# A change to a kernel

A Trainium2 kernel in raw Bass. Each change is traced through the code before it is run; then its result is given, and at the end why.

## The inputs

The reference program's inputs, by name, type and shape:

~~~text
x: float32 [8, 512, 1024]
ctx_2048: float32 [8, 512, 1024]
g_xattn: float32 [1]
g_ffn: float32 [1]
L0_xattn_time_decay: float32 [1024]
L0_xattn_time_first: float32 [1024]
L0_ffn_conv_w: float32 [1024, 2]
L0_ffn_Wq: float32 [1024, 512]
L0_ffn_Wk: float32 [1024, 512]
L0_ffn_Wv: float32 [1024, 1024]
L0_ffn_Wg: float32 [1024, 1024]
L0_ffn_router_w: float32 [16, 64, 2]
L0_ffn_Wout: float32 [1024, 1024]
~~~

## The kernel

This version passes the check below. Parts that the changes do not touch are left out, as marked.

~~~python
from contextlib import ExitStack
import concourse.bass as bass
from concourse import mybir
F32 = mybir.dt.float32
F16 = mybir.dt.float16
BF16 = mybir.dt.bfloat16
ALU = mybir.AluOpType
ACT = mybir.ActivationFunctionType
AX_X = mybir.AxisListType.X
AMAX = bass.bass_isa.ReduceOp.max
P = 128
NB = 8
TT = P // NB
SEG = TT + 1
C = 1024
KC = C // P
HALF = C // 2
H = 16
DK = 32
DV = 64
HG = 4
NG = H // HG
EPS = 1e-5
SHIFT = 40.0
U_MAX = 87.0
TINY = 1e-30
LN_BOUND = float(C) ** 0.5
HEAD_BOUND = float(DV) ** 0.5
W_TOP = 2.0 ** 14
H_TOP = 2.0 ** 15
G_TOP = 2.0 ** 14
UNITS = ("q", "k", "v0", "v1", "g0", "g1", "o0", "o1")
UQ, UK, UV, UG, UO = 0, 1, 2, 4, 6
def flamingo_layer(nc, x, ctxt, g_xattn, g_ffn, decay_cols, first_cols, conv_cols, w_q, w_k, w_v, w_g,
                   router, w_out, identity, causal, cos_rows, sin_rows, count_rows, head_rows, out):
    T = x.shape[1]
    N = T // TT
    LOOPED = (N - 3) // 3 * 3
# ... lines 39 to 43 left out
    with ExitStack() as ctx:
        def sb(name, shape, dt=F32):
            return ctx.enter_context(nc.sbuf_tensor(name, shape, dt))
        def bank(name):
            return ctx.enter_context(nc.psum_tensor(name, [P, HALF], F32))
        def sem(name):
            return ctx.enter_context(nc.semaphore(name))
        w_hi = sb("w_hi", [P, len(UNITS), KC, HALF], F16)
        w_lo = sb("w_lo", [P, len(UNITS), KC, HALF], F16)
        x_ring = sb("x_ring", [P, 3, C])
        vx = sb("vx", [P, C])
        ek = sb("ek", [P, C])
# ... lines 56 to 77 left out
        causal_m = sb("causal_m", [P, P])
# ... lines 79 to 84 left out
        def col(n):
            at[0] += n
            return small[:, at[0] - n:at[0]]
        dk = col(KC)
        eu = col(KC)
        cw0, cw1 = col(KC), col(KC)
        mx = col(len(UNITS) + 1)
        sw = col(len(UNITS) + 1)
        inv = col(len(UNITS))
# ... lines 94 to 100 left out
        ve1, ve2 = col(1), col(1)
        rs1, rs2 = col(1), col(1)
        nm1, nm2 = col(1), col(1)
        nb1, nb2 = col(1), col(1)
        delta = col(H)
        sgn = col(H)
        pr = col(H)
        coef = col(H)
        ctmp = col(H)
        osum = col(H)
        ossq = col(H)
        ftmp = col(H)
        fac = col(H)
        gmx = col(1)
        grc = col(1)
        gsc = col(1)
        usc = col(2)
        carry_b = sb("carry_b", [P, KC * NB])
        carry_a = sb("carry_a", [P, KC * NB])
        ps_t = (bank("ps_t0"), bank("ps_t1"))
        ps_g = (bank("ps_g0"), bank("ps_g1"))
        ps_s = (bank("ps_s0"), bank("ps_s1"))
        ps_o = (bank("ps_o0"), bank("ps_o1"))
        s_const, s_w = sem("const_loaded"), [sem(f"weight_loaded{n}") for n in range(4)]
        s_x, s_vl, s_store = sem("x_loaded"), sem("v_loaded"), sem("out_stored")
        s_cwmax, s_wsum, s_wall, s_wsc, s_whi, s_wlo = (sem(n) for n in
            ("conv_bound", "wsum_done", "wbound_all", "wscale_done", "whi_done", "wlo_done"))
        s_router, s_base = sem("router_loaded"), sem("base_done")
        s_ca, s_cv, s_cp = sem("const_act"), sem("const_dve"), sem("const_pool")
        s_etp, s_evp, s_yp, s_xnp = sem("ek_transposed"), sem("ev_transposed"), sem("y_transposed"), sem("xn_transposed")
        s_qp, s_kp, s_vp, s_gp, s_up = sem("q_proj"), sem("k_proj"), sem("v_proj"), sem("g_proj"), sem("out_proj")
        s_qtp, s_ktp, s_gtp = sem("q_transposed"), sem("k_transposed"), sem("gated_transposed")
        s_cump, s_sp, s_op = sem("cum_matmul"), sem("scores_matmul"), sem("o_matmul")
        s_bn1, s_ag1, s_rs1, s_nb1, s_e, s_ev = (sem(n) for n in
            ("bn1", "aggr1", "rstd1", "nbias1", "ek_done", "ev_done"))
        s_sega, s_segb = sem("seg_den_copied"), sem("seg_num_copied")
        s_fda, s_fdb = sem("first_den"), sem("first_num")
        s_sca, s_scb, s_sva, s_svb = sem("scan_den"), sem("scan_num"), sem("save_den"), sem("save_num")
        s_den, s_num, s_rec, s_y, s_x2 = (sem(n) for n in
            ("den_done", "num_done", "recip_done", "y_done", "x2_done"))
        s_bn2, s_ag2, s_rs2, s_nb2, s_xn = (sem(n) for n in
            ("bn2", "aggr2", "rstd2", "nbias2", "xn_done"))
        s_z, s_z2, s_pre, s_h, s_hhi, s_hlo = (sem(n) for n in
# ... lines 144 to 147 left out
        s_vr, s_dl = sem("v_router"), sem("delta_done")
        s_sgn, s_sv, s_th, s_pr, s_cum, s_cf = (sem(n) for n in
            ("sign_done", "signed_v", "tanh_done", "prob_done", "cum_done", "coef_done"))
        s_sm = sem("dve_small")
        s_qb, s_p, s_ob, s_o = sem("q_block"), sem("probs_done"), sem("o_part"), sem("o_done")
        s_os, s_oc, s_sq, s_ss = sem("o_sum"), sem("o_centred"), sem("o_square"), sem("o_var")
        s_os2 = sem("o_mean")
# ... lines 155 to 161 left out
        flat = "p u k n -> p (u k n)"
        stage = (w_hi[:, UO:UO + 2, :, :].rearrange(flat).bitcast(F32),
                 w_lo[:, UO:UO + 2, :, :].rearrange(flat).bitcast(F32), work[:, 0, :], work[:, 1, :])
        def wait_lo(eng, u):
            eng.wait_ge(s_wlo, u + 1)
        def unit(w, u):
            return w[:, u, :, :].rearrange("p k n -> p (k n)")
        def seg4(lo, hi):
            return seg[:, :].rearrange("p (c b t) -> p c t b", c=KC, b=NB)[:, :, lo:hi, :]
        seg_rows = seg[:, :].rearrange("p (s t) -> p s t", t=SEG)
        def tok(ap):
            return ap.rearrange("p (c t b) -> p c t b", t=TT, b=NB)
        def per_chunk(cols, lo, hi, n):
            return cols[:, lo:hi].rearrange("p (c o) -> p c o", o=1).to_broadcast([P, hi - lo, n])
        def per_head(cols, lo, hi, n):
            return cols[:, lo:hi].rearrange("p (h o) -> p h o", o=1).to_broadcast([P, hi - lo, n])
        def by_head(ap, d):
            return ap.rearrange("p (h d) -> p h d", d=d)
        def after(eng, s, value):
            if not isinstance(value, int) or value > 0:
                eng.wait_ge(s, value)
        def pipeline(eng, step):
            step(0, 0, True, True, True, False)
            with eng.Fori(1, LOOPED + 1, 3) as i:
                for r in range(3):
                    step(i + r, (1 + r) % 3, True, True, True, True)
            for i in range(LOOPED + 1, N - 2):
                step(i, i % 3, True, True, True, True)
            step(N - 2, (N - 2) % 3, True, True, False, True)
            step(N - 1, (N - 1) % 3, True, False, False, True)
            step(N, N % 3, False, False, False, True)
# ... lines 193 to 207 left out
        def _(sp):
            def load_x(j, slot):
                sp.dma_start(x_ring[:, slot, :], x_t[bass.ds(j * TT, TT), :, :]).then_inc(s_x, 16)
            def load_v(j):
                sp.dma_start(vx[:, :], v_t[bass.ds(j * TT, TT), :, :]).then_inc(s_vl, 16)
            def load_unit(u):
                if u >= 4:
                    sp.wait_ge(s_whi, u - 3)
                    wait_lo(sp, u - 4)
                sp.dma_start(stage[u % 4].rearrange("p (k n) -> p k n", k=KC),
                             w_src[u].rearrange("(k p) n -> p k n", p=P)).then_inc(s_w[u % 4], 16)
            load_x(0, 0)
            load_v(0)
# ... lines 221 to 235 left out
            load_unit(5)
            sp.wait_ge(s_xnp, 2)
            load_v(1)
            load_unit(6)
            load_unit(7)
            sp.wait_ge(s_base, 1)
            def step(i, slot, main, nxt, nxt2, prev):
                if prev:
                    after(sp, s_fin, 2 * i)
                    sp.dma_start(out_t[bass.ds((i - 1) * TT, TT), :, :], x_ring[:, (slot + 2) % 3, :])\
                      .then_inc(s_store, 16)
                if nxt2:
                    after(sp, s_store, 16 * i)
                    load_x(i + 2, (slot + 2) % 3)
                    after(sp, s_xnp, 2 * (i + 2))
                    load_v(i + 2)
            pipeline(sp, step)
            sp.wait_ge(s_store, 16 * N)
        @block.tensor
        def _(pe):
            def transposes(dst, src, s):
                for n in range(4):
                    last = nc.tensor.transpose(dst[:, n * P:(n + 1) * P], src[:, n * P:(n + 1) * P], ident[:, :])
                last.then_inc(s, 1)
            def project(dst, a_hi, a_lo, u, s, part=None):
                for kc in range(KC) if part is None else range(part * KC // 2, (part + 1) * KC // 2):
                    hi, lo = (a[:, kc * P:(kc + 1) * P] for a in (a_hi, a_lo))
                    nc.tensor.matmul(dst[:, :], hi, w_hi[:, u, kc, :], start=(kc == 0), stop=False)
                    nc.tensor.matmul(dst[:, :], hi, w_lo[:, u, kc, :], start=False, stop=False)
                    last = nc.tensor.matmul(dst[:, :], lo, w_hi[:, u, kc, :], start=False, stop=(kc == KC - 1))
                if part != 0:
                    last.then_inc(s, 1)
            def unit_ready(i, u):
                if isinstance(i, int) and i == 0:
                    pe.wait_ge(s_whi, u + 1)
                    wait_lo(pe, u)
            def step(i, slot, main, nxt, nxt2, prev):
                n, p = i + 1, i - 1
                if main:
                    unit_ready(i, UQ)
                    after(pe, s_hlo, 2 * i + 1)
                    after(pe, s_sg, 2 * i - 1)
                    project(ps_g[0], h_hi, h_lo, UQ, s_qp, 0)
                if nxt:
                    for g in range(2):
                        after(pe, s_e, n + 1)
                        after(pe, s_z, 2 * n)
                        after(pe, s_z2, 2 * n)
                        transposes(ps_t[g], ek[:, g * HALF:(g + 1) * HALF], s_etp)
                if main:
                    after(pe, s_hlo, 2 * (i + 1))
                    project(ps_g[0], h_hi, h_lo, UQ, s_qp, 1)
                    unit_ready(i, UK)
                    after(pe, s_sg, 2 * i)
                    project(ps_g[1], h_hi, h_lo, UK, s_kp, 0)
                if nxt:
                    for g in range(2):
                        after(pe, s_ev, n + 1)
                        after(pe, s_fda, 2 * n + g + 1)
                        transposes(ps_t[g], vx[:, g * HALF:(g + 1) * HALF], s_evp)
                if main:
                    project(ps_g[1], h_hi, h_lo, UK, s_kp, 1)
                    unit_ready(i, UV)
                    after(pe, s_q, i + 1)
                    project(ps_g[0], h_hi, h_lo, UV, s_vp)
                    for g in range(2):
                        after(pe, (s_rq, s_rk)[g], i + 1)
                        if nxt:
                            after(pe, s_fdb, 2 * n + g + 1)
                        elif g == 0:
                            after(pe, s_z, 2 * (i + 1))
                            after(pe, s_z2, 2 * (i + 1))
                        transposes(ps_t[g], (rot_q, rot_k)[g], (s_qtp, s_ktp)[g])
                    unit_ready(i, UV + 1)
                    after(pe, s_k, i + 1)
                    project(ps_g[1], h_hi, h_lo, UV + 1, s_vp, 0)
                if prev:
                    for g in range(2):
                        after(pe, s_gt, p + 1)
                        if main:
                            after(pe, (s_qt, s_kt)[g], i + 1)
                        else:
                            after(pe, s_gtlo, 2 * p)
                        transposes(ps_t[g], o_sb[:, g * HALF:(g + 1) * HALF], s_gtp)
                if main:
                    project(ps_g[1], h_hi, h_lo, UV + 1, s_vp, 1)
                if prev:
                    for g in range(2):
                        if main:
                            after(pe, s_vc, 2 * i + g + 1)
                        else:
                            after(pe, s_sg, 2 * p + g + 1)
                        for part in range(2):
                            if g == 0:
                                after(pe, s_gtlo, 2 * p + part + 1)
                            project(ps_g[g], gt_hi, gt_lo, UO + g, s_up, part)
                            if nxt and (g, part) == (0, 1):
                                y_transposes(n, p, prev)
                elif nxt:
                    y_transposes(n, p, prev)
                if main:
                    after(pe, s_sgn, i + 1)
                    after(pe, s_p, 4 * i)
                    nc.tensor.matmul(ps_s[0][:, 0:H], causal_m[:, :], sgn, start=True, stop=True)\
                      .then_inc(s_cump, 1)
                if nxt:
                    for g in range(2):
                        after(pe, s_xn, n + 1)
                        after(pe, s_x2, 2 * n + g + 1)
                        transposes(ps_t[g], vx[:, g * HALF:(g + 1) * HALF], s_xnp)
                if main:
                    for g in range(2):
                        unit_ready(i, UG + g)
                        if prev:
                            after(pe, s_fin, 2 * p + g + 1)
                        else:
                            after(pe, s_vc, 2 * i + g + 1)
                        for part in range(2):
                            project(ps_g[g], h_hi, h_lo, UG + g, s_gp, part)
                            if (g, part) == (0, 0):
                                scores(i, 0)
                                scores(i, 1)
                            elif (g, part) != (1, 1):
                                values(i, g)
                                scores(i, g + 2)
                    values(i, 2)
                    values(i, 3)
            def y_transposes(n, p, prev):
                for g in range(2):
                    after(pe, s_y, 2 * n + g + 1)
                    after(pe, s_fdb, 2 * n + g + 1)
                    if prev:
                        after(pe, s_gtlo, 2 * p + g + 1)
                    elif not isinstance(n, int) or n >= 1:
                        after(pe, (s_qt, s_kt)[g], n)
                    transposes(ps_t[g], fb[:, g * HALF:(g + 1) * HALF], s_yp)
            def scores(i, g):
                after(pe, s_qb, 4 * i + g + 1)
                after(pe, s_kt, i + 1)
                after(pe, s_p, 4 * i + g - 1)
                if g == 0:
                    after(pe, s_cum, i + 1)
                nc.tensor.matmul(ps_s[g % 2][:, :], k_sb[:, g * P:(g + 1) * P], q_blk[g % 2],
                                 start=True, stop=True).then_inc(s_sp, 1)
            def values(i, g):
                after(pe, s_p, 4 * i + g + 1)
                after(pe, s_sv, i + 1)
                after(pe, s_o, 4 * i + g - 1)
                for h in range(HG):
                    last = nc.tensor.matmul(ps_o[g % 2][:, h * P:(h + 1) * P], probs[g % 2][:, h * P:(h + 1) * P],
                                            v2[:, g * HG + h, :, :].rearrange("p s d -> p (s d)"),
                                            start=True, stop=True)
                last.then_inc(s_op, 1)
            pe.wait_ge(s_const, 16 * 7)
            step(-1, 2, False, True, True, False)
            pipeline(pe, step)
        @block.scalar
        def _(act):
            A = nc.scalar.activation
            act.wait_ge(s_const, 16 * 7)
            A(dk, dk, ACT.Exp).then_inc(s_ca, 1)
            act.wait_ge(s_ca, 1)
            A(dk, dk, ACT.Exp, scale=-1.0).then_inc(s_ca, 1)
            act.wait_ge(s_cv, 9)
            A(eu, eu, ACT.Exp).then_inc(s_ca, 1)
            A(tg, tg, ACT.Tanh).then_inc(s_ca, 1)
            A(delta[:, 0:KC], cw0, ACT.Abs).then_inc(s_ca, 1)
            A(sgn[:, 0:KC], cw1, ACT.Abs).then_inc(s_ca, 1)
            def bound_unit(u):
                act.wait_ge(s_w[u % 4], 16 * (u // 4 + 1))
                if u >= UO:
                    wait_lo(act, UG)
                A(unit(w_hi, u).bitcast(BF16), stage[u % 4], ACT.Abs, accum_out=mx[:, u:u + 1]).then_inc(s_wsum, 1)
            def split_unit(u):
                act.wait_ge(s_wsc, u + 1)
                A(unit(w_hi, u), stage[u % 4], ACT.Copy, scale=sw[:, u:u + 1]).then_inc(s_whi, 1)
            def exp_k(j, slot):
                act.wait_ge(s_nb1, j + 1)
                after(act, s_etp, 2 * j)
                A(ek[:, :], x_ring[:, slot, :], ACT.Exp, scale=rs1, bias=nb1).then_inc(s_e, 1)
            def fill_segments(j, ps_sem, carry, saved, free, free_at, done):
                after(act, free, free_at)
                after(act, saved, j)
                A(seg_rows[:, :, 0], carry[:, :], ACT.Copy).then_inc(done, 1)
                for g in range(2):
                    act.wait_ge(ps_sem, 2 * j + g + 1)
                    A(seg4(1, SEG)[:, g * 4:(g + 1) * 4, :, :], tok(ps_t[g][:, :]), ACT.Copy).then_inc(done, 1)
            def step(i, slot, main, nxt, nxt2, prev):
                n, p = i + 1, i - 1
                if nxt:
                    fill_denominator(n)
                if prev:
                    after(act, s_oc, p + 1)
                    after(act, s_sp, 4 * (p + 1))
                    A(squares, o_sb, ACT.Square).then_inc(s_sq, 1)
                if main:
                    if isinstance(i, int) and i == 0:
                        wait_lo(act, UO)
                        wait_lo(act, UO + 1)
                    act.wait_ge(s_qp, i + 1)
                    after(act, s_qb, 4 * i)
                    A(q_sb, ps_g[0][:, :], ACT.Silu, scale=inv[:, UQ:UQ + 1]).then_inc(s_q, 1)
                    if nxt:
                        fill_numerator(n)
                    act.wait_ge(s_kp, i + 1)
                    after(act, s_sp, 4 * i)
                    A(k_sb, ps_g[1][:, :], ACT.Copy, scale=inv[:, UK:UK + 1]).then_inc(s_k, 1)
                elif nxt:
                    fill_numerator(n)
                if main:
                    copy_v(i, 0)
                    act.wait_ge(s_qtp, i + 1)
                    A(q_sb, ps_t[0][:, :], ACT.Copy).then_inc(s_qt, 1)
                    act.wait_ge(s_ktp, i + 1)
                    A(k_sb, ps_t[1][:, :], ACT.Copy).then_inc(s_kt, 1)
                if prev:
                    for g in range(2):
                        act.wait_ge(s_gtp, 2 * p + g + 1)
                        act.wait_ge(s_ss, p + 1)
                        A(gt_hi[:, g * HALF:(g + 1) * HALF], ps_t[g][:, :], ACT.Copy).then_inc(s_gthi, 1)
                if main:
                    copy_v(i, 1)
                    act.wait_ge(s_dl, 2 * (i + 1))
                    after(act, s_cf, i)
                    A(pr, delta, ACT.Abs).then_inc(s_th, 1)
                    act.wait_ge(s_th, 2 * i + 1)
                    A(pr, pr, ACT.Tanh, scale=0.5).then_inc(s_th, 1)
                if nxt:
                    normed_x(n, (slot + 1) % 3)
                if main:
                    silu_gate(i, 0)
                if nxt:
                    silu_h(n)
                    split_h(n, 0)
                if main:
                    silu_gate(i, 1)
                if nxt:
                    split_h(n, 1)
                if nxt2:
                    exp_k(i + 2, (slot + 2) % 3)
            def fill_denominator(n):
                fill_segments(n, s_etp, carry_b, s_sva, s_pre, n, s_sega)
            def normed_x(n, slot):
                act.wait_ge(s_nb2, n + 1)
                act.wait_ge(s_evp, 2 * n + 2)
                A(vx[:, :], x_ring[:, slot, :], ACT.Identity, scale=rs2, bias=nb2).then_inc(s_xn, 1)
            def silu_h(n):
                act.wait_ge(s_pre, n + 1)
                A(fa[:, :], fa[:, :], ACT.Silu).then_inc(s_h, 1)
            def split_h(n, g):
                act.wait_ge(s_h, n + 1)
                after(act, s_gp, 2 * n)
                A(h_hi[:, g * HALF:(g + 1) * HALF], fa[:, g * HALF:(g + 1) * HALF], ACT.Copy,
                  scale=sw[:, len(UNITS):len(UNITS) + 1]).then_inc(s_hhi, 1)
            def fill_numerator(n):
                act.wait_ge(s_sva, n + 1)
                fill_segments(n, s_evp, carry_a, s_svb, s_den, n + 1, s_segb)
            def silu_gate(i, g):
                act.wait_ge(s_gp, 2 * i + g + 1)
                after(act, s_og, i)
                after(act, s_gm, i)
                A(sg[:, g * HALF:(g + 1) * HALF], ps_g[g][:, :], ACT.Silu,
                  scale=inv[:, UG + g:UG + g + 1]).then_inc(s_sg, 1)
            def copy_v(i, g):
                act.wait_ge(s_vp, 2 * i + g + 1)
                after(act, s_op, 4 * i)
                A(v2[:, g * 8:(g + 1) * 8, 0, :], by_head(ps_g[g][:, :], DV), ACT.Copy,
                  scale=inv[:, UV + g:UV + g + 1]).then_inc(s_vc, 1)
            exp_k(0, 0)
            fill_denominator(0)
            bound_unit(0)
            fill_numerator(0)
            bound_unit(1)
            split_unit(0)
            bound_unit(2)
            split_unit(1)
            bound_unit(3)
            split_unit(2)
            normed_x(0, 0)
            bound_unit(4)
            split_unit(3)
            silu_h(0)
            split_h(0, 0)
            split_h(0, 1)
            split_unit(4)
            bound_unit(5)
            split_unit(5)
            exp_k(1, 1)
            bound_unit(6)
            split_unit(6)
            bound_unit(7)
            split_unit(7)
            pipeline(act, step)
        @block.vector
        def _(dve):
            V = nc.vector
            U = len(UNITS)
            def scale_of(u, top, count):
                dve.wait_ge(s_wall, count)
                V.tensor_scalar(mx[:, u:u + 1], mx[:, u:u + 1], TINY, None, ALU.max).then_inc(s_sm, 1)
                dve.wait_ge(s_sm, 3 * count - 2)
                V.reciprocal(sw[:, u:u + 1], mx[:, u:u + 1]).then_inc(s_sm, 1)
                dve.wait_ge(s_sm, 3 * count - 1)
                V.tensor_scalar(sw[:, u:u + 1], sw[:, u:u + 1], top, None, ALU.mult).then_inc(s_sm, 1)
                dve.wait_ge(s_sm, 3 * count)
            def set_scale(u):
                scale_of(u, W_TOP, u + 2)
                V.tensor_scalar(inv[:, u:u + 1], mx[:, u:u + 1], mx[:, U:U + 1],
                                LN_BOUND / (W_TOP * H_TOP), ALU.mult, ALU.mult).then_inc(s_wsc, 1)
            def lo_unit(u):
                dve.wait_ge(s_whi, u + 1)
                if u >= UO:
                    wait_lo(dve, UG + 1)
                V.scalar_tensor_tensor(unit(w_lo, u), stage[u % 4], sw[:, u:u + 1], unit(w_hi, u),
                                       ALU.mult, ALU.subtract).then_inc(s_wlo, 1)
            def norm_stats(j, src, st, mv, s_bn, s_ag):
                after(dve, s_ag, j)
                for g in range(2):
                    last = V.bn_stats(st[:, 6 * g:6 * g + 6], src[:, g * HALF:(g + 1) * HALF])
                last.then_inc(s_bn, 1)
                dve.wait_ge(s_cv, 8)
                dve.wait_ge(s_bn, j + 1)
                V.bn_aggr(mv, st).then_inc(s_ag, 1)
            def recurrence_terms(n, done, dst, first):
                for g in range(2):
                    dve.wait_ge(done, 3 * n + g + 2)
                    V.tensor_tensor(dst[:, g * HALF:(g + 1) * HALF].rearrange("p (c n) -> p c n", n=P),
                                    ps_t[g][:, :].rearrange("p (c n) -> p c n", n=P),
                                    per_chunk(eu, 4 * g, 4 * g + 4, P), ALU.mult).then_inc(first, 1)
            def scan(n, scanned, carry, saved):
                V.tensor_tensor_scan(seg[:, :], decay[:, :], seg[:, :], 0.0, ALU.mult, ALU.add).then_inc(scanned, 1)
                dve.wait_ge(scanned, n + 1)
                V.tensor_copy(carry[:, :], seg_rows[:, :, TT]).then_inc(saved, 1)
                if isinstance(n, int) and n == 0:
                    V.tensor_copy(seg_rows[:, :, 0], seg_rows[:, :, 1]).then_inc(s_y0, 1)
                    dve.wait_ge(s_y0, 1 if carry is carry_b else 2)
            def add_state(dst, done):
                V.tensor_tensor(tok(dst), tok(dst), seg4(0, TT), ALU.add).then_inc(done, 1)
            def step(i, slot, main, nxt, nxt2, prev):
                n, p = i + 1, i - 1
                o_h = by_head(o_sb, DV)
                if prev:
                    dve.wait_ge(s_o, 4 * (p + 1))
                    after(dve, s_oc, p)
                    V.tensor_reduce(osum, o_h, AX_X, ALU.add).then_inc(s_os, 1)
                    dve.wait_ge(s_os, p + 1)
                    V.tensor_scalar(osum, osum, 1.0 / DV, None, ALU.mult).then_inc(s_os2, 1)
# ... lines 583 to 586 left out
                if prev:
                    dve.wait_ge(s_sq, p + 1)
                    V.tensor_reduce(ossq, by_head(squares, DV), AX_X, ALU.add).then_inc(s_ss, 1)
                if nxt:
                    denominator_add(n)
# ... lines 592 to 614 left out
                if main:
                    for g in range(2):
                        dve.wait_ge(s_vr, 2 * i + g + 1)
                        V.tensor_reduce(delta[:, g * 8:(g + 1) * 8], by_head(tmp[:, g * HALF:(g + 1) * HALF], DV),
                                        AX_X, ALU.add).then_inc(s_dl, 1)
                    dve.wait_ge(s_dl, 2 * (i + 1))
                    after(dve, s_sv, i)
                    V.tensor_scalar(sgn, delta, 0.0, 2.0, ALU.is_ge, ALU.mult).then_inc(s_ob, 1)
                    dve.wait_ge(s_ob, 5 * i + 1)
                    V.tensor_scalar(sgn, sgn, -1.0, None, ALU.add).then_inc(s_sgn, 1)
                if nxt:
                    residual(n, (slot + 1) % 3)
# ... lines 627 to 629 left out
                if main:
                    dve.wait_ge(s_cump, i + 1)
                    after(dve, s_cf, i)
                    V.tensor_tensor(ctmp, ps_s[0][:, 0:H], sgn, ALU.mult).then_inc(s_cum, 1)
                    dve.wait_ge(s_cum, i + 1)
                    V.tensor_scalar(ctmp, ctmp, cnt_c[:, :], None, ALU.add).then_inc(s_pr, 1)
# ... lines 636 to 667 left out
                if main:
                    head_out(i, 2)
                    head_out(i, 3)
            def final(p, g, slot):
                part = slice(g * HALF, (g + 1) * HALF)
                dve.wait_ge(s_up, 2 * p + g + 1)
                V.scalar_tensor_tensor(x_ring[:, slot, part], ps_g[g][:, :], usc[:, g:g + 1], x_ring[:, slot, part],
                                       ALU.mult, ALU.add).then_inc(s_fin, 1)
            def denominator_scan(n):
                after(dve, s_hlo, 2 * n)
                recurrence_terms(n, s_sega, fa, s_fda)
                scan(n, s_sca, carry_b, s_sva)
            def denominator_add(n):
                dve.wait_ge(s_fda, 2 * n + 2)
                add_state(fa, s_den)
            def numerator(n):
                after(dve, s_yp, 2 * n)
                recurrence_terms(n, s_segb, fb, s_fdb)
                scan(n, s_scb, carry_a, s_svb)
                dve.wait_ge(s_fdb, 2 * n + 2)
                add_state(fb, s_num)
            def recurrence_output(n, g):
                part = slice(g * HALF, (g + 1) * HALF)
                dve.wait_ge(s_den, n + 1)
                V.reciprocal(fa[:, part], fa[:, part]).then_inc(s_rec, 1)
                dve.wait_ge(s_num, n + 1)
                dve.wait_ge(s_rec, 2 * n + g + 1)
                V.tensor_tensor(fb[:, part], fb[:, part], fa[:, part], ALU.mult).then_inc(s_y, 1)
            def residual(n, slot):
                xs = x_ring[:, slot, :]
                for g in range(2):
                    dve.wait_ge(s_yp, 2 * n + g + 1)
                    part = slice(g * HALF, (g + 1) * HALF)
                    V.scalar_tensor_tensor(xs[:, part], ps_t[g][:, :], tg[:, 0:1], xs[:, part],
                                           ALU.mult, ALU.add).then_inc(s_x2, 1)
                dve.wait_ge(s_x2, 2 * (n + 1))
                norm_stats(n, xs, st2, mv2, s_bn2, s_ag2)
            def conv_sum(n):
                dve.wait_ge(s_z, 2 * (n + 1))
                dve.wait_ge(s_z2, 2 * (n + 1))
                V.tensor_tensor(tok(fa[:, :])[:, :, :, 1:NB], tok(fa[:, :])[:, :, :, 1:NB],
                                tok(seg[:, 0:C])[:, :, :, 0:NB - 1], ALU.add).then_inc(s_pre, 1)
            def h_low(n):
                for g in range(2):
                    dve.wait_ge(s_hhi, 2 * n + g + 1)
                    part = slice(g * HALF, (g + 1) * HALF)
                    V.scalar_tensor_tensor(h_lo[:, part], fa[:, part], sw[:, U:U + 1], h_hi[:, part],
                                           ALU.mult, ALU.subtract).then_inc(s_hlo, 1)
            def conv_products(n, g):
                dve.wait_ge(s_y, 2 * n + 2)
                dve.wait_ge(s_xnp, 2 * n + g + 1)
                V.tensor_tensor(fa[:, g * HALF:(g + 1) * HALF].rearrange("p (c n) -> p c n", n=P),
                                ps_t[g][:, :].rearrange("p (c n) -> p c n", n=P),
                                per_chunk(cw1, 4 * g, 4 * g + 4, P), ALU.mult).then_inc(s_z, 1)
                V.tensor_tensor(seg[:, g * HALF:(g + 1) * HALF].rearrange("p (c n) -> p c n", n=P),
                                ps_t[g][:, :].rearrange("p (c n) -> p c n", n=P),
                                per_chunk(cw0, 4 * g, 4 * g + 4, P), ALU.mult).then_inc(s_z2, 1)
            def mask(i, g):
                dve.wait_ge(s_sp, 4 * i + g + 1)
                after(dve, s_op, 4 * i + g - 1)
                if g < 2:
                    dve.wait_ge(s_ktp, i + 1)
                V.tensor_tensor(probs[g % 2].rearrange("p (h l) -> p h l", h=HG),
                                ps_s[g % 2][:, :].rearrange("p (h l) -> p h l", h=HG),
                                causal_m[:, :].rearrange("p (o l) -> p o l", o=1)
                                .to_broadcast([P, HG, P]), ALU.mult).then_inc(s_p, 1)
            def gate_scale(i):
                dve.wait_ge(s_sg, 2 * (i + 1))
                after(dve, s_us, i)
                V.tensor_reduce(gmx, sg, AX_X, ALU.max, apply_absolute_value=True).then_inc(s_gm, 1)
                dve.wait_ge(s_gm, i + 1)
                V.tensor_scalar(gmx, gmx, TINY, None, ALU.max).then_inc(s_gm2, 1)
                dve.wait_ge(s_gm2, i + 1)
                after(dve, s_gs, i)
# ... lines 742 to 745 left out
                V.tensor_scalar(gsc, grc, G_TOP / HEAD_BOUND, None, ALU.mult).then_inc(s_gs, 1)
            def first_norm(j, slot):
                dve.wait_ge(s_x, 16 * (j + 1))
                norm_stats(j, x_ring[:, slot, :], st1, mv1, s_bn1, s_ag1)
            def q_block(i, g):
                dve.wait_ge(s_qt, i + 1)
                after(dve, s_sp, 4 * i + g - 1)
                if g < 2:
                    after(dve, s_up, 2 * i)
                V.tensor_tensor(q_blk[g % 2].rearrange("p (h l) -> p h l", h=HG),
                                q_sb[:, g * P:(g + 1) * P].rearrange("p (o l) -> p o l", o=1)
                                .to_broadcast([P, HG, P]),
                                head_m[:, :].rearrange("p (h o) -> p h o", o=1).to_broadcast([P, HG, P]),
                                ALU.mult).then_inc(s_qb, 1)
            def head_out(i, g):
                dve.wait_ge(s_op, 4 * i + g + 1)
                after(dve, s_gtp, 2 * i)
                both = ps_o[g % 2][:, :].rearrange("p (h s d) -> p h s d", h=HG, s=2)
                part = by_head(tmp[:, g * HG * DV:(g + 1) * HG * DV], DV)
                V.tensor_tensor(part, both[:, :, 1, :], per_head(sgn, g * HG, (g + 1) * HG, DV), ALU.mult)\
                 .then_inc(s_ob, 1)
                dve.wait_ge(s_ob, 5 * i + g + 2)
                V.tensor_tensor(by_head(o_sb[:, g * HG * DV:(g + 1) * HG * DV], DV), both[:, :, 0, :], part,
                                ALU.add).then_inc(s_o, 1)
            for cols, value in ((nhalf, -0.5), (eps_c, EPS), (dv_c, 1.0 / DV), (shift1, -SHIFT), (shift2, 0.0)):
                V.memset(cols, value).then_inc(s_cv, 1)
            V.memset(carry_a[:, :], 0.0).then_inc(s_cv, 1)
            V.memset(carry_b[:, :], 0.0).then_inc(s_cv, 1)
            V.memset(decay[:, :], 0.0).then_inc(s_cv, 1)
            dve.wait_ge(s_const, 16 * 7)
            V.tensor_scalar(eu, eu, U_MAX, None, ALU.min).then_inc(s_cv, 1)
            first_norm(0, 0)
            dve.wait_ge(s_cv, 9)
            dve.wait_ge(s_ca, 6)
            V.tensor_copy(decay[:, :].rearrange("p (c b t) -> p c b t", c=KC, b=NB)[:, :, :, 1:SEG],
                          dk.rearrange("p (c o q) -> p c o q", o=1, q=1).to_broadcast([P, KC, NB, TT]))\
             .then_inc(s_cv, 1)
            V.tensor_tensor(delta[:, 0:KC], delta[:, 0:KC], sgn[:, 0:KC], ALU.add).then_inc(s_cv, 1)
            dve.wait_ge(s_cv, 11)
            V.tensor_reduce(mx[:, U:U + 1], delta[:, 0:KC], AX_X, ALU.max).then_inc(s_cwmax, 1)
            scale_of(U, H_TOP / LN_BOUND, 1)
            denominator_scan(0)
            denominator_add(0)
            numerator(0)
            set_scale(0)
            recurrence_output(0, 0)
            recurrence_output(0, 1)
            set_scale(1)
            lo_unit(0)
            residual(0, 0)
            set_scale(2)
            lo_unit(1)
            set_scale(3)
            conv_products(0, 0)
            conv_products(0, 1)
            conv_sum(0)
            first_norm(1, 1)
            set_scale(4)
            lo_unit(2)
            h_low(0)
            lo_unit(3)
            set_scale(5)
            lo_unit(4)
            dve.wait_ge(s_router, 16 * 7)
            V.tensor_tensor(router_d[:, :], router_d[:, :], x_ring[:, 2, :], ALU.subtract).then_inc(s_base, 1)
            lo_unit(5)
            set_scale(6)
            lo_unit(6)
            set_scale(7)
            for g in range(2):
                V.tensor_scalar(base[:, g:g + 1], mx[:, UO + g:UO + g + 1], tg[:, 1:2], 1.0 / W_TOP,
                                ALU.mult, ALU.mult).then_inc(s_base, 1)
            lo_unit(7)
            dve.wait_ge(s_base, 3)
            pipeline(dve, step)
        @block.gpsimd
        def _(pool):
            G = nc.gpsimd
            U = len(UNITS)
            def bound_all(u, s, count):
                pool.wait_ge(s, count)
                G.partition_all_reduce(mx[:, u:u + 1], mx[:, u:u + 1], P, AMAX).then_inc(s_wall, 1)
            def norm_scale(j, mv, ve, rs, nm, nb, shift, s_ag, s_rs, s_nb):
                pool.wait_ge(s_ag, j + 1)
                G.tensor_tensor(ve, mv[:, 1:2], eps_c[:, 0:1], ALU.add).then_inc(s_rs, 1)
                pool.wait_ge(s_rs, 3 * j + 1)
                G.tensor_tensor(rs, ve, nhalf[:, 0:1], ALU.pow).then_inc(s_rs, 1)
                pool.wait_ge(s_rs, 3 * j + 2)
                after(pool, s_nb, j)
                G.tensor_tensor(nm, mv[:, 0:1], rs, ALU.mult).then_inc(s_rs, 1)
                pool.wait_ge(s_rs, 3 * j + 3)
                G.tensor_tensor(nb, shift, nm, ALU.subtract).then_inc(s_nb, 1)
            def first_scale(j):
                norm_scale(j, mv1, ve1, rs1, nm1, nb1, shift1, s_ag1, s_rs1, s_nb1)
            def second_scale(j):
                norm_scale(j, mv2, ve2, rs2, nm2, nb2, shift2, s_ag2, s_rs2, s_nb2)
            def exp_kv(j):
                pool.wait_ge(s_e, j + 1)
                pool.wait_ge(s_vl, 16 * (j + 1))
                G.tensor_tensor(vx[:, :], vx[:, :], ek[:, :], ALU.mult).then_inc(s_ev, 1)
            def head_factors(p):
                pool.wait_ge(s_ss, p + 1)
                pool.wait_ge(s_cf, p + 1)
                G.tensor_tensor(ftmp, coef, coef, ALU.mult).then_inc(s_fp, 1)
                pool.wait_ge(s_fp, 6 * p + 1)
                G.tensor_tensor(ftmp, ftmp, ossq, ALU.mult).then_inc(s_fp, 1)
                pool.wait_ge(s_fp, 6 * p + 2)
                G.tensor_tensor(ftmp, ftmp, dv_c, ALU.mult).then_inc(s_fp, 1)
                pool.wait_ge(s_fp, 6 * p + 3)
                G.tensor_tensor(ftmp, ftmp, eps_c, ALU.add).then_inc(s_fp, 1)
                pool.wait_ge(s_fp, 6 * p + 4)
                G.tensor_tensor(fac, ftmp, nhalf, ALU.pow).then_inc(s_fp, 1)
                pool.wait_ge(s_fp, 6 * p + 5)
                G.tensor_tensor(fac, fac, coef, ALU.mult).then_inc(s_fp, 1)
                pool.wait_ge(s_fp, 6 * p + 6)
                pool.wait_ge(s_gs, p + 1)
                G.tensor_tensor(fac, fac, gsc.to_broadcast([P, H]), ALU.mult).then_inc(s_f, 1)
            def step(i, slot, main, nxt, nxt2, prev):
                n, p = i + 1, i - 1
                if prev:
                    pool.wait_ge(s_sq, p + 1)
                    pool.wait_ge(s_sg, 2 * (p + 1))
                    G.tensor_tensor(o_sb, o_sb, sg, ALU.mult).then_inc(s_og, 1)
                if prev:
                    head_factors(p)
                if main:
                    pool.wait_ge(s_k, i + 1)
                    after(pool, s_op, 4 * i)
# ... lines 874 to 877 left out
                    for g in range(2):
                        pool.wait_ge(s_vc, 2 * i + g + 1)
                        G.tensor_tensor(by_head(tmp[:, g * HALF:(g + 1) * HALF], DV), v2[:, g * 8:(g + 1) * 8, 0, :],
                                        by_head(router_d[:, g * HALF:(g + 1) * HALF], DV), ALU.mult)\
                         .then_inc(s_vr, 1)
                if nxt:
                    second_scale(n)
                if main:
                    pool.wait_ge(s_sgn, i + 1)
                    G.tensor_tensor(v2[:, :, 1, :], v2[:, :, 0, :], per_head(sgn, 0, H, DV), ALU.mult)\
                     .then_inc(s_sv, 1)
                if nxt2:
                    first_scale(i + 2)
                if nxt2:
                    exp_kv(i + 2)
            pool.wait_ge(s_cv, 8)
            first_scale(0)
            bound_all(U, s_cwmax, 1)
            exp_kv(0)
            for u in range(4):
                bound_all(u, s_wsum, u + 1)
            second_scale(0)
            bound_all(4, s_wsum, 5)
            first_scale(1)
            bound_all(5, s_wsum, 6)
            exp_kv(1)
            bound_all(6, s_wsum, 7)
            bound_all(7, s_wsum, 8)
            pool.wait_ge(s_router, 16 * 7)
            pool.wait_ge(s_base, 1)
            pipeline(pool, step)
_INPUTS = ("x", "ctx_2048", "g_xattn", "g_ffn", "decay", "first", "conv", "wq", "wk", "wv", "wg", "router", "wout",
           "identity", "causal", "cos", "sin", "count", "heads")
def _shape_constants():
    import numpy as np
    f = np.float32
    t, b = np.arange(P) // NB, np.arange(P) % NB
    inv_freq = (f(1.0) / f(10000.0) ** (np.arange(0, DK, 2, dtype=f) / f(DK))).astype(f)
    angle = b.astype(f)[:, None] * inv_freq[None, :]
    cos, sin = np.cos(angle).astype(f), np.sin(angle).astype(f)
    return {
        "identity": np.eye(P, dtype=f),
        "causal": ((t[:, None] == t[None, :]) & (b[:, None] <= b[None, :])).astype(f),
# ... lines 921 to 925 left out
def kernel(**inputs):
# ... lines 927 to 930 left out
    layout = {
        "x": a["x"], "ctx_2048": a["ctx_2048"],
        "g_xattn": a["g_xattn"].reshape(1, 1), "g_ffn": a["g_ffn"].reshape(1, 1),
        "decay": a["L0_xattn_time_decay"].reshape(KC, P).T, "first": a["L0_xattn_time_first"].reshape(KC, P).T,
        "conv": a["L0_ffn_conv_w"].reshape(KC, P, 2).transpose(2, 1, 0),
        "wq": a["L0_ffn_Wq"], "wk": a["L0_ffn_Wk"], "wv": a["L0_ffn_Wv"], "wg": a["L0_ffn_Wg"],
        "router": a["L0_ffn_router_w"].reshape(C, 2).T, "wout": a["L0_ffn_Wout"],
# ... lines 938 to 941 left out
    for name in _INPUTS:
        arr = np.ascontiguousarray(layout[name])
        arrays[f"in_{name}"] = arr
        args.append(nc.dram_tensor(f"in_{name}", arr.shape, mybir.dt.from_np(arr.dtype), kind="ExternalInput").ap())
    out = nc.dram_tensor("out", a["x"].shape, F32, kind="ExternalOutput").ap()
# ... lines 947 to 950 left out
~~~

## The check

Each version is built for the chip and then run in the instruction-level simulator with its race detector on. The run must end, and the outputs must be finite and agree with the reference within bounds. A version can fail by a data race, a semaphore race, a deadlock, NaN or inf, wrong values, a read of memory that it has not written, or a refusal by the build. The simulator fills memory that was never written with NaN and refuses most reads of bytes that still belong to an earlier tile. The race detector takes semaphore waits and drains, with what follows from them, as order. Queue order serves between TensorE's matmuls and transposes, except in the row-tile case below; on another engine it does not order a compute instruction's write after an earlier compute instruction's read, whatever the distance. It also counts as data races, when nothing orders them, two engines on one PSUM bank and 32-partition quadrant, reads included; two matmuls from different row tiles of one tiling mode into one bank and quadrant; and two Pool instructions in which different Q7 cores both read or both write the same 16 partitions, the cores being counted from each operand's start partition. A wait on an engine's compute instruction covers its earlier compute instructions. Most reads of SBUF or PSUM bytes last written under another tensor's name are refused, padding included.

## Change 1, to the kernel above

~~~diff
--- before.py
+++ after.py
@@ -123,8 +123,8 @@
         ps_o = (bank("ps_o0"), bank("ps_o1"))
         s_const, s_w = sem("const_loaded"), [sem(f"weight_loaded{n}") for n in range(4)]
         s_x, s_vl, s_store = sem("x_loaded"), sem("v_loaded"), sem("out_stored")
-        s_cwmax, s_wsum, s_wall, s_wsc, s_whi, s_wlo = (sem(n) for n in
-            ("conv_bound", "wsum_done", "wbound_all", "wscale_done", "whi_done", "wlo_done"))
+        s_max, s_wsum, s_wall, s_wsc, s_whi, s_wlo = (sem(n) for n in
+            ("max_done", "wsum_done", "wbound_all", "wscale_done", "whi_done", "wlo_done"))
         s_router, s_base = sem("router_loaded"), sem("base_done")
         s_ca, s_cv, s_cp = sem("const_act"), sem("const_dve"), sem("const_pool")
         s_etp, s_evp, s_yp, s_xnp = sem("ek_transposed"), sem("ev_transposed"), sem("y_transposed"), sem("xn_transposed")
@@ -278,7 +278,7 @@
                     project(ps_g[0], h_hi, h_lo, UQ, s_qp, 0)
                 if nxt:
                     for g in range(2):
-                        after(pe, s_e, n + 1)
+                        after(pe, s_e, 2 * n + g + 1)
                         after(pe, s_z, 2 * n)
                         after(pe, s_z2, 2 * n)
                         transposes(ps_t[g], ek[:, g * HALF:(g + 1) * HALF], s_etp)
@@ -333,16 +333,10 @@
                                 y_transposes(n, p, prev)
                 elif nxt:
                     y_transposes(n, p, prev)
-                if main:
-                    after(pe, s_sgn, i + 1)
-                    after(pe, s_p, 4 * i)
-                    nc.tensor.matmul(ps_s[0][:, 0:H], causal_m[:, :], sgn, start=True, stop=True)\
-                      .then_inc(s_cump, 1)
-                if nxt:
-                    for g in range(2):
-                        after(pe, s_xn, n + 1)
-                        after(pe, s_x2, 2 * n + g + 1)
-                        transposes(ps_t[g], vx[:, g * HALF:(g + 1) * HALF], s_xnp)
+                if main and prev:
+                    sign_sums(i)
+                if nxt and prev or not main:
+                    xn_transposes(n)
                 if main:
                     for g in range(2):
                         unit_ready(i, UG + g)
@@ -353,13 +347,29 @@
                         for part in range(2):
                             project(ps_g[g], h_hi, h_lo, UG + g, s_gp, part)
                             if (g, part) == (0, 0):
-                                scores(i, 0)
-                                scores(i, 1)
+                                if prev:
+                                    scores(i, 0)
+                                    scores(i, 1)
+                                else:
+                                    sign_sums(i)
                             elif (g, part) != (1, 1):
+                                if (g, part) == (0, 1) and not prev:
+                                    scores(i, 0)
+                                    scores(i, 1)
+                                    xn_transposes(n)
                                 values(i, g)
                                 scores(i, g + 2)
                     values(i, 2)
                     values(i, 3)
+            def sign_sums(i):
+                after(pe, s_sgn, i + 1)
+                after(pe, s_p, 4 * i)
+                nc.tensor.matmul(ps_s[0][:, 0:H], causal_m[:, :], sgn, start=True, stop=True).then_inc(s_cump, 1)
+            def xn_transposes(n):
+                for g in range(2):
+                    after(pe, s_xn, 2 * n + g + 1)
+                    after(pe, s_x2, 2 * n + g + 1)
+                    transposes(ps_t[g], vx[:, g * HALF:(g + 1) * HALF], s_xnp)
             def y_transposes(n, p, prev):
                 for g in range(2):
                     after(pe, s_y, 2 * n + g + 1)
@@ -412,7 +422,9 @@
             def exp_k(j, slot):
                 act.wait_ge(s_nb1, j + 1)
                 after(act, s_etp, 2 * j)
-                A(ek[:, :], x_ring[:, slot, :], ACT.Exp, scale=rs1, bias=nb1).then_inc(s_e, 1)
+                for g in range(2):
+                    part = slice(g * HALF, (g + 1) * HALF)
+                    A(ek[:, part], x_ring[:, slot, part], ACT.Exp, scale=rs1, bias=nb1).then_inc(s_e, 1)
             def fill_segments(j, ps_sem, carry, saved, free, free_at, done):
                 after(act, free, free_at)
                 after(act, saved, j)
@@ -478,7 +490,9 @@
             def normed_x(n, slot):
                 act.wait_ge(s_nb2, n + 1)
                 act.wait_ge(s_evp, 2 * n + 2)
-                A(vx[:, :], x_ring[:, slot, :], ACT.Identity, scale=rs2, bias=nb2).then_inc(s_xn, 1)
+                for g in range(2):
+                    part = slice(g * HALF, (g + 1) * HALF)
+                    A(vx[:, part], x_ring[:, slot, part], ACT.Identity, scale=rs2, bias=nb2).then_inc(s_xn, 1)
             def silu_h(n):
                 act.wait_ge(s_pre, n + 1)
                 A(fa[:, :], fa[:, :], ACT.Silu).then_inc(s_h, 1)
@@ -523,7 +537,6 @@
             exp_k(1, 1)
             bound_unit(6)
             split_unit(6)
-            bound_unit(7)
             split_unit(7)
             pipeline(act, step)
         @block.vector
@@ -782,7 +795,7 @@
              .then_inc(s_cv, 1)
             V.tensor_tensor(delta[:, 0:KC], delta[:, 0:KC], sgn[:, 0:KC], ALU.add).then_inc(s_cv, 1)
             dve.wait_ge(s_cv, 11)
-            V.tensor_reduce(mx[:, U:U + 1], delta[:, 0:KC], AX_X, ALU.max).then_inc(s_cwmax, 1)
+            V.tensor_reduce(mx[:, U:U + 1], delta[:, 0:KC], AX_X, ALU.max).then_inc(s_max, 1)
             scale_of(U, H_TOP / LN_BOUND, 1)
             denominator_scan(0)
             denominator_add(0)
@@ -810,6 +823,9 @@
             V.tensor_tensor(router_d[:, :], router_d[:, :], x_ring[:, 2, :], ALU.subtract).then_inc(s_base, 1)
             lo_unit(5)
             set_scale(6)
+            dve.wait_ge(s_w[(U - 1) % 4], 32)
+            V.tensor_reduce(mx[:, U - 1:U], stage[(U - 1) % 4], AX_X, ALU.max,
+                            apply_absolute_value=True).then_inc(s_max, 1)
             lo_unit(6)
             set_scale(7)
             for g in range(2):
@@ -840,7 +856,7 @@
             def second_scale(j):
                 norm_scale(j, mv2, ve2, rs2, nm2, nb2, shift2, s_ag2, s_rs2, s_nb2)
             def exp_kv(j):
-                pool.wait_ge(s_e, j + 1)
+                pool.wait_ge(s_e, 2 * (j + 1))
                 pool.wait_ge(s_vl, 16 * (j + 1))
                 G.tensor_tensor(vx[:, :], vx[:, :], ek[:, :], ALU.mult).then_inc(s_ev, 1)
             def head_factors(p):
@@ -892,7 +908,7 @@
                     exp_kv(i + 2)
             pool.wait_ge(s_cv, 8)
             first_scale(0)
-            bound_all(U, s_cwmax, 1)
+            bound_all(U, s_max, 1)
             exp_kv(0)
             for u in range(4):
                 bound_all(u, s_wsum, u + 1)
@@ -902,7 +918,7 @@
             bound_all(5, s_wsum, 6)
             exp_kv(1)
             bound_all(6, s_wsum, 7)
-            bound_all(7, s_wsum, 8)
+            bound_all(U - 1, s_max, 2)
             pool.wait_ge(s_router, 16 * 7)
             pool.wait_ge(s_base, 1)
             pipeline(pool, step)
~~~

### Trace

**Step 1, the hunks in order.**
- Semaphores: `s_cwmax` is renamed `s_max`. Its increments and waits appear in later hunks.
- PE, ek transposes: the wait becomes `s_e` at 2n+g+1 and touches `ek` halves and `ps_t[g]`.
- PE, step body: the sign matmul moves under `if main and prev`, and the xn transposes under `if nxt and prev or not main`. They touch `ps_s[0]`, `ps_t`, `s_cump` and `s_xnp`.
- PE, gate loop: when `prev` is false, `sign_sums`, `scores` 0/1 and `xn_transposes` sit between the projection parts. Two helpers are added, with `s_xn` at 2n+g+1.
- ACT `exp_k`: two half writes of `ek`, two `s_e` increments.
- ACT `normed_x`: two half writes of `vx`, two `s_xn` increments.
- ACT prologue: `bound_unit(7)` is removed.
- DVE: the conv bound increments `s_max`. A new abs-max `tensor_reduce` of `stage[3]` goes into `mx[:, 7:8]`.
- Pool: `exp_kv` waits `s_e` at 2(j+1), `bound_all(U, s_max, 1)` replaces the old name, and `bound_all(U - 1, s_max, 2)` replaces the wait on `s_wsum` 8.

**Step 2, `s_e` counts.** `exp_k(0)` gives 1 and 2, `exp_k(1)` gives 3 and 4, and `exp_k(j)` ends at 2j+2. PE for n=0 waits 1 then 2, and for n=1 waits 3 then 4. Pool's `exp_kv(j)` waits 2j+2, which is both halves. Overwriting `ek` is still held by `after(act, s_etp, 2 * j)` before both halves. The counts agree.

**Step 3, the bound of unit 7.** Does the new reduce see loaded data? `load_unit(7)` uses `stage[3]` and `s_w[3]`, whose first load was unit 3 (16) and second is unit 7 (32). `dve.wait_ge(s_w[(U - 1) % 4], 32)` matches. The load waits `s_whi` 4 and `s_wlo` 4. `lo_unit(3)` is earlier on DVE and `split_unit(3)` earlier on ACT, so no cycle arises. `s_max` is 1 after the conv bound and 2 after this reduce. Pool's `bound_all(7)` then makes `s_wall` 9, and `set_scale(7)` waits `u + 2` = 9.

`s_wsum` now stops at 7, and the largest remaining wait on it is 7. The reduce reads SBUF F32 and writes an SBUF [P,1] column, with the same keyword as `gate_scale` uses, so its operands are legal.

**Step 4, what went with `bound_unit(7)`.** It carried `act.wait_ge(s_w[3], 32)` and `wait_lo(act, UG)`. `split_unit(7)` waits `s_wsc` 8, set by `set_scale(7)`, which follows the Pool reduction, which follows the DVE reduce, which follows the load. The chain covers the load. The second wait remains in `bound_unit(6)`, ahead on ACT, so the `w_hi` bytes that alias `stage[0]` are free. Nothing reads the BF16 scratch.

**Step 5, values for unit 7.** Formerly `mx` held an accumulated sum of |w|; now it holds the largest |w|. The scale is `W_TOP / mx`, so |w·scale| is at most 16384, which fits fp16. `base` uses the same `mx[:, UO + g]`, so the unscaling follows. Sums of 1024 products at 2^14 times 2^14 stay near 2^38 in fp32. No wrong value comes from here.

**Step 6, `vx` and `s_xn`.** `normed_x(n)` ends at 2n+2 and PE waits 2n+1 and 2n+2. Both writes follow `act.wait_ge(s_evp, 2 * n + 2)`. SP reloads `vx` after `s_xnp` 2(i+2), unchanged. Counts for n in 0..N-1 reach 2N at most.

**Step 7, step 0 on PE.** main=True, nxt=True, prev=False. `y_transposes(1)` runs, then `project(ps_g[0], ..., 0)`, `sign_sums(0)`, part 1, scores 0 and 1, `xn_transposes(1)`, values 0, scores 2.

Does anything circle? `sign_sums(0)` needs `s_sgn` 1, from `delta`, from `copy_v`, all ahead of it. `xn_transposes(1)` needs `s_xn` 3, whose `normed_x(1)` precedes `silu_gate(0, 0)` on ACT. It also needs `s_x2` 3, from `residual(1)` after `s_yp`. The DVE order of `q_block`, `mask` and `conv_products` lies partly in omitted lines of `step`. A cycle there can be neither shown nor excluded. `scores(0, 0)` still waits `s_cum` before overwriting `ps_s[0]`.

**Step 8, the new guard over all calls.** The condition is `nxt and prev or not main`, which parses as `(nxt and prev) or (not main)`.
- step(-1): main False, so `xn_transposes(0)` is issued, as needed.
- step(0): False; the gate loop issues n=1.
- steps 1..N-2: True, issuing n=i+1.
- step(N-1): nxt False and main True give False, correct.
- step(N): `step(N, N % 3, False, False, False, True)` has main False, so `not main` is True.

The old guard `if nxt` skipped the block at step(N). Now `xn_transposes(N + 1)` is issued there.

**Step 9, following that call.** With n = N+1 and g = 0, PE executes `after(pe, s_xn, 2 * n + g + 1)`, which is a wait for 2N+3. Who increments `s_xn`? Only `normed_x`, called as `normed_x(0, 0)` and under `if nxt` for n = 1..N-1. The total is 2N. ACT's step(N) has nxt False and adds none. `s_x2` is also wanted at 2N+3 and ends at 2N. Nothing can supply the missing counts.

**Step 10, does the run still end?** In step(N) the gated transposes and output projections come before this call, so `s_up`, `s_fin` and the last store can complete. SP, ACT, DVE and Pool can then finish. PE stays at its wait, so its stream never ends. The outputs may be right, yet the run does not terminate.

**Step 11, weighing.** Every schedule reaches the PE wait for `s_xn` 2N+3 against a final 2N. The printed lines show no earlier race: the riskiest reuse, `stage[3]` and `w_hi` unit 7, is closed through `s_w[3]`, `s_wall` and `s_wsc`. The possible step 0 cycle in the omitted lines would also be a hang. The forecast is a deadlock, at the last pipeline step on PE.

Verdict before the run: it deadlocks (chance of passing: 2 in 100).

### Result

The version deadlocked.

~~~text
DeadlockException: Deadlock detected!
simulate(): machine quiescent with 5 timeline(s) still parked — deadlock:
  The program has branches, so an instruction said to be still to come may never run.
  Core 0: PE is stuck at I-2907 (EventSemaphore, just before kernel.py:258): xn_done (Sem157) is 64 and must be >= 67. Everything found on this core that adds to it has run; ACT I-3492 (Activation, kernel.py:495) is the last in program order.
  Core 0: SP is stuck at I-5795 (EventSemaphore, just after kernel.py:245): barrier_Pool_Activation_PE_DVE_SP_release (Sem97) is 0 and must be >= 1. PL I-5798 (EventSemaphore) would add 4, but comes 1 instruction after I-5797, where PL is stuck.
  Core 0: PL is stuck at I-5797 (EventSemaphore, just after kernel.py:878): barrier_Pool_Activation_PE_DVE_SP_gather (Sem96) is 3 and must be >= 4. PE I-5790 (Drain, just after kernel.py:258) would add 1, but comes 11 instructions after I-2907, where PE is stuck.
  Core 0: DVE is stuck at I-5793 (EventSemaphore, just after kernel.py:687): barrier_Pool_Activation_PE_DVE_SP_release (Sem97) is 0 and must be >= 1. PL I-5798 (EventSemaphore) would add 4, but comes 1 instruction after I-5797, where PL is stuck.
  Core 0: ACT is stuck at I-5789 (EventSemaphore, just after kernel.py:467): barrier_Pool_Activation_PE_DVE_SP_release (Sem97) is 0 and must be >= 1. PL I-5798 (EventSemaphore) would add 4, but comes 1 instruction after I-5797, where PL is stuck.
~~~

## Trying a fix

Steps 8 and 9 found it. The message's `xn_done` at 64 is their 2N with N = 32, and 67 is 2N + 3, asked by `xn_transposes(N + 1)` in PE's last step. A repair must demand `nxt` in both arms of the guard, keeping the call at step(-1) and none at step(0).

~~~diff
--- before.py
+++ after.py
@@ -336,5 +336,5 @@
                 if main and prev:
                     sign_sums(i)
-                if nxt and prev or not main:
+                if nxt and (prev or not main):
                     xn_transposes(n)
                 if main:
~~~

The guard now holds at step(-1) and at steps 1 to N-2, and the gate loop issues n = 1, so `s_xn` and `s_xnp` both end at 2N. The simulator already ran all of PE's work before the final wait, so a cycle at step 0 is excluded. What remains is a wrong value that the deadlock could have hidden, mainly around unit 7 or the moved matmuls; the trace found none. Chance of passing: 88 in 100.

The patched version passed the check.

The run confirms the one-line patch: step(N) no longer asks for a 67th count. It cures the fault and gives up none of the change. The first try's "must demand `nxt` in both arms" is too strong: `not main and not prev` in the second arm would also admit step(-1) and refuse step(N). The patched version was not run on a chip.

## Why change 1 failed

The rule that decides the case is Python's: `and` binds tighter than `or`, so `nxt` did not govern the second arm of the guard. Before the change, the plain `if nxt:` kept PE's transposes to the steps for which ACT's `normed_x` also runs, which is under `if nxt` as well.

A chip would hang as well. The wait is for a count that no instruction supplies, and the Trainium skill's page "Debugging Trainium Hangs" lists unsatisfiable semaphore waits among the causes of hangs.

The trace in hindsight. Steps 8 and 9 decided it, and both hold. Step 10 is false where it says "SP, ACT, DVE and Pool can then finish": their kernel work is done, but all four are parked at the closing barrier, which lacks PE's Drain. The other counts recompute: `s_e` 2j+2, `s_w[3]` 32, `s_wall` 9, `s_wsum` 7. Step 7 left a possible cycle in step 0 open because of left-out lines. The message settles it: PE had passed step 0 and stood in step(N), and the patched version keeps step 0's order and passes.

To carry over. When a guard on a block of waits gains `or` beside `and`, evaluate it for every flag combination that the pipeline passes, the final drain step included. For any newly admitted call, compare its wait values with the semaphore's final count.
